# A change to a kernel

A Trainium2 kernel in raw Bass for eight cores. Each change is traced through the code before it is run; then its result is given, and at the end why.

## The inputs

From the reference program:

~~~python
kernel_name = 'mk_xattn_seq_d2_seqx_r4_d8e294'
~~~

The reference program's inputs, by name, type and shape, before any split over the cores:

~~~text
x: float32 [8, 256, 512]
ctx_2048: float32 [8, 256, 512]
L0_xattn_Wq: float32 [32, 256]
L0_xattn_bq: float32 [32]
L0_xattn_Wk: float32 [32, 256]
L0_xattn_bk: float32 [32]
L0_xattn_Wv: float32 [256, 256]
L0_xattn_bv: float32 [256]
L1_xattn_ln1_w: float32 [512]
L1_xattn_ln1_b: float32 [512]
L1_xattn_ln2_w: float32 [512]
L1_xattn_ln2_b: float32 [512]
L1_xattn_maa_x: float32 [512]
L1_xattn_maa_w1: float32 [512, 160]
L1_xattn_maa_w2: float32 [5, 32, 512]
L1_xattn_maa_stack: float32 [1, 5, 512]
L1_xattn_time_decay: float32 [512]
L1_xattn_td_w1: float32 [512, 64]
L1_xattn_td_w2: float32 [64, 512]
L1_xattn_u: float32 [32, 16, 1]
L1_xattn_Wr: float32 [512, 512]
L1_xattn_Wk: float32 [512, 512]
L1_xattn_Wv: float32 [512, 512]
L1_xattn_Wg: float32 [512, 512]
L1_xattn_Wo: float32 [512, 512]
L1_xattn_gn_w: float32 [512]
L1_xattn_gn_b: float32 [512]
L1_xattn_ffn_maa_k: float32 [512]
L1_xattn_ffn_maa_r: float32 [512]
L1_xattn_Wfk: float32 [512, 512]
L1_xattn_Wfr: float32 [512, 512]
L1_xattn_Wfv: float32 [512, 512]
~~~

## The kernel

This version passes the check below. Parts that the changes do not touch are left out, as marked.

~~~python
from contextlib import ExitStack
import concourse.bass as bass
from concourse import mybir
ALU = mybir.AluOpType
ACT = mybir.ActivationFunctionType
AX_X, AX_XY = mybir.AxisListType.X, mybir.AxisListType.XY
F32 = mybir.dt.float32
NCORES = 8
P = 128
TOK, E = 256, 512
NH = 2
T = TOK // NH
NT = E // P
DQ = 32
H, D = 32, 16
SL = E // P
G = D // SL
DM, DD = 32, 64
NMIX = 5
MIX_K, MIX_W, MIX_V, MIX_R, MIX_G = range(NMIX)
ROW = TOK + 1
# ... lines 22 to 28 stand in the diff
CROWS = GP * SL
NCH = SL * G // GP
NS = 6
# ... lines 32 to 34 left out
VECS = ["ln1_w", "ln1_b", "maa_x", "time_decay", "u", "gn_w", "gn_b", "ln2_w", "ln2_b", "ffn_k", "ffn_r"]
# ... lines 36 to 39 left out
CONST_W = MAA0 + NMIX * SL
# ... lines 41 to 49 stand in the diff
FILLS = {"load": 12, "shift": 4, "h": 2}
_INS = ["wqk", "bqk", "ctx", "x", "wv", "consts", "heads", "state", "maa_w1", "maa_w2", "td_w1", "td_w2",
        "Wv", "Wk", "Wr", "Wg", "Wo", "Wfk", "Wfr", "Wfv"]
def xattn_rwkv_kernel(nc, io, out_dram):
    with ExitStack() as ctx:
        def sb(name, *shape):
            return ctx.enter_context(nc.sbuf_tensor(name, list(shape), F32))
        def sem(name):
            return ctx.enter_context(nc.semaphore(name))
        states = sb("states", P, NS, CROWS, T)
# ... lines 60 to 63 left out
        wv = sb("wv", P, NH, TOK)
        consts = sb("consts", P, CONST_W)
        heads = sb("heads", P, HEADS_W)
# ... lines 67 to 74 stand in the diff
        ident = consts[:, IDENT0:IDENT0 + P]
        bv = consts[:, BV0:BV0 + NH]
        vecs = {n: consts[:, VEC0 + i * SL:VEC0 + (i + 1) * SL] for i, n in enumerate(VECS)}
        maa_stack = consts[:, MAA0:MAA0 + NMIX * SL].rearrange("p (f s) -> p f s", s=SL)
# ... lines 79 to 87 left out
        vT = sb("vT", P, NT, TOK)
# ... lines 89 to 92 left out
        x_res = sb("x_res", P, NH, E)
        xn = sb("xn", P, NH, E)
# ... lines 95 to 102 stand in the diff
        k_sb, v_sb, gate = (sb(n, P, SL, TOK) for n in ["k_sb", "v_sb", "gate"])
        w_tok1, k_mod = (x[:, :, :].rearrange("p a (c t) -> p (a c) t", t=TOK) for x in (x_in, ctx_in))
# ... lines 105 to 116 stand in the diff
        xn2 = xn
        xc, sx2 = xa, sx
# ... lines 119 to 124 left out
        bank = [ctx.enter_context(nc.psum_tensor(f"bank{i}", [P, 512], F32)) for i in range(8)]
        reduce_bank, head_bank, wo_bank, xcT_bank, fill_bank = bank[3], bank[4], bank[7], bank[6], bank[7]
        decay_bank = (bank[5], bank[1])
        var_of, rstd_of = xcT_bank[:, 0:T], xcT_bank[:, T:2 * T]
# ... lines 129 to 134 left out
        def slots(ps):
            return ps[:, :].rearrange("p (s t) -> p s t", t=T)
        def toks(h):
            return slice(h * T, (h + 1) * T)
# ... lines 139 to 144 left out
        w_qk, ctx_landed, w_bqk, w_v0, w_const, w_heads, w_state, w_mix = (sem(n) for n in [
# ... lines 146 to 148 left out
        spread_ready = sem("spread_ready")
        vrep_landed = [sem(f"vrep{gp}_landed") for gp in range(G // GP)]
        out_stored = sem("out_stored")
        consts_set = sem("consts_set")
# ... lines 153 to 156 left out
        attnT_ready = [sem(f"attnT{n}_ready") for n in range(NT)]
# ... lines 158 to 167 stand in the diff
        tw_ready, rate_ready, decay_ready, first_decay_ready = sem("tw_ready"), sem("rate_ready"), sem("decay_ready"), sem("first_decay_ready")
        w_ready, pair_decay_ready, pair_decay0_ready = sem("w_ready"), sem("pair_decay_ready"), sem("pair_decay0_ready")
        k_ready, v_ready, k_second_ready = sem("k_ready"), sem("v_ready"), sem("k_second_ready")
        k_first0_ready, k_first_ready = sem("k_first0_ready"), sem("k_first_ready")
        gate_ready, gate_w_ready = sem("gate_ready"), sem("gate_w_ready")
        pool_kv_ready, added, pool_added = sem("pool_kv_ready"), sem("added"), sem("pool_added")
        kv_ready, row0_ready, scanned, prod_ready, reduced = (sem(n) for n in [
            "kv_ready", "row0_ready", "scanned", "prod_ready", "reduced"])
        bonus_ready, bonus_filled, bonus_v_ready = sem("bonus_ready"), sem("bonus_filled"), sem("bonus_v_ready")
        uk_ready = sem("uk_ready")
# ... lines 178 to 184 stand in the diff
        shift_diff_ready, shift_filled, sx2_first_ready = sem("shift_diff_ready"), sem("shift_filled"), sem("sx2_first_ready")
# ... lines 186 to 188 left out
        fk1_filled = sem("fk1_filled")
# ... lines 190 to 196 stand in the diff
        KEYS_READY = (2, 3)
        def drained(h, use):
# ... lines 199 to 204 left out
            if use == "m2":
                return (xm_ready[MIX_V], 1) if h > 0 else (slot_mixed, SL)
            if use == "td2" and h == 0:
# ... lines 208 to 215 stand in the diff
            return bank[FRONT_BANKS[h, use]]
        def filled(h, use):
            return AT[h, use] + 1
# ... lines 219 to 225 stand in the diff
            s, gp = divmod(c, G // GP)
            v_rows = vrep[:, gp * GP:(gp + 1) * GP, :, toks(h)].rearrange("p g s t -> p (g s) t")
            k_row = k_mod[:, s, toks(h)].unsqueeze(1).to_broadcast([P, CROWS, T])
            return products_of(h, c)[:, :, :], v_rows, k_row
# ... lines 230 to 234 left out
        def _(sp):
            def load(dst, src, s):
                sp.dma_start(dst, src).then_inc(s, 16)
# ... lines 238 to 243 left out
            load(consts[:], io["consts"], w_const)
            load(w_proj["Wv"][:], io["Wv"], w_landed["Wv"])
# ... lines 246 to 252 stand in the diff
                load(w_proj[n][:], io[n], w_landed[n])
            load(heads[:], io["heads"], w_heads)
# ... lines 255 to 260 left out
            for g in range(G):
                for to in range(G):
                    sp.dma_start(vrep[H * to:H * (to + 1), g, :, toks(1)], v_sb[H * g:H * (g + 1), :, toks(1)]).then_inc(vrep_landed[g // GP], 16)
            for h in range(NH):
                for c, cols in enumerate(FV_COLS):
                    sp.wait_ge(out_ready, h * len(FV_COLS) + c + 1)
# ... lines 267 to 273 stand in the diff
            def fill(n, idle=fill_bank):
# ... lines 275 to 321 left out
            def claim(h, use):
                ps = FRONT_BANKS[h, use]
                before = [u for u in FRONT[:AT[h, use]] if FRONT_BANKS[u] == ps]
                if before:
                    pe.wait_ge(*drained(*before[-1]))
                return bank[ps]
# ... lines 328 to 333 left out
            def front_w1_first():
                pe.wait_ge(w_mix, W_MIX)
                ps = claim(0, "w1")
                for s in range(SL):
# ... lines 338 to 369 stand in the diff
                        if early:
                            last.then_inc(slot_filled, 1)
                        if s == SL - 1:
                            last.then_inc(front_filled, 1)
            def first_values():
                for s in range(SL):
                    pe.wait_ge(values_centred, s + 1)
                    pe.wait_ge(xv_ready, s + 1)
                    for o in range(SL):
# ... lines 379 to 383 left out
                        if s == SL - 1:
                            last.then_inc(front_filled, 1)
            def project(h, use, name, f, outs=range(SL), last_part=True):
# ... lines 387 to 395 stand in the diff
                pe.wait_ge(v_ready, SL)
                ps = claim(0, f"spread{g}")
                for to in range(G):
                    last = mm(ps[H * to:H * (to + 1), :], ident[:, H * g:H * (g + 1)], v_sb[:, :, toks(0)], start=True, stop=True)
                last.then_inc(front_filled, 1)
# ... lines 401 to 414 stand in the diff
                pe.wait_ge(v_ready, SL + 1)
# ... lines 416 to 445 left out
            def back_residual(h):
                if h > 0:
                    pe.wait_ge(xr2_ready, h * SL)
                pe.wait_ge(gate_ready, 1)
                pe.wait_ge(x_mid_ready, h + 1)
# ... lines 451 to 457 stand in the diff
                    pe.wait_ge(normed, SL + s + 1 if h > 0 else SL)
                    last = mm(wo_bank[:, :], yw[:, s, toks(h)], w_tok["Wo"][:, s, :], start=False, stop=(s == SL - 1))
# ... lines 460 to 524 left out
            mix(0, MIX_V, MIX_W, MIX_K, MIX_R)
# ... lines 526 to 542 stand in the diff
            mix(1, MIX_W, MIX_R)
            project(1, "k", "Wk", MIX_K)
# ... lines 545 to 556 stand in the diff
            project(1, "g", "Wg", MIX_G, range(0, 1), last_part=False)
# ... lines 558 to 582 left out
        def _(dve):
# ... lines 584 to 634 left out
            def front_ln(h):
# ... lines 636 to 638 left out
                v.bn_aggr(ln_mv[:, h, :], ln_stat[:, h, :]).then_inc(mv_ready, 1)
                if h == 0:
                    return
# ... lines 642 to 650 stand in the diff
                dve.wait_ge(w_const, 16)
                dve.wait_ge(xa_prev_ready, 1)
                for s in range(SL):
                    now = xa[:, s, h * T + 1:(h + 1) * T + 1]
                    dve.wait_ge(xa_ready, s + 1)
                    v.tensor_tensor(sx[:, s, toks(h)], xa[:, s, h * T:(h + 1) * T], now, ALU.subtract).then_inc(sx_ready, 1)
                    dve.wait_ge(sx_ready, s + 1)
# ... lines 658 to 673 stand in the diff
                    if s in VALUE_SLOT_BANK:
# ... lines 675 to 682 left out
            def first_decay():
                dve.wait_ge(w_ready, 1)
                v.tensor_tensor(pair_decay[:, 0, 0, 1:T1], firsts(w_tok1[:, 0:1, toks(0)])[:, 0, :], seconds(w_tok1[:, 0:1, toks(0)])[:, 0, :], ALU.mult).then_inc(pair_decay0_ready, 1)
                dve.wait_ge(xm_ready[MIX_R], 1)
                dve.wait_ge(pair_decay0_ready, 1)
                v.tensor_copy(decay_rows(0), pair_decay[:, 0, 0, :].unsqueeze(1).to_broadcast([P, SROWS, T1])).then_inc(first_decay_ready, 1)
# ... lines 689 to 706 left out
            def wkv_receptance(h):
# ... lines 708 to 711 left out
                v.tensor_tensor(seconds(ps), seconds(ps), firsts(w_tok1[:, :, toks(h)]), ALU.mult).then_inc(r_mod_ready, 1)
            def wkv_bonus_v(h):
# ... lines 714 to 731 stand in the diff
                dve.wait_ge(row0_ready, 1 + h * (c // 2 + 1))
                if h * NCH + c < DVE_KV:
# ... lines 734 to 744 left out
            def wkv_prod(h, c, n=1):
# ... lines 746 to 748 left out
                r_row = slots(front_bank(h, "r"))[:, s, :].rearrange("p (m e) -> p m e", e=2).unsqueeze(1).to_broadcast([P, n * CROWS, HT, 2])
                freed = h * NCH + c + n - 1 - NS
                if freed >= 0:
                    dve.wait_ge(reduced, freed // (G // GP) + 1)
                st = pairs[:, c:c + n, :, 0:HT].rearrange("p b r m -> p (b r) m").unsqueeze(3).to_broadcast([P, n * CROWS, HT, 2])
# ... lines 754 to 776 stand in the diff
                        scale.then_inc(normed, 1)
                        continue
# ... lines 779 to 784 stand in the diff
# ... lines 785 to 810 left out
            def back_out(h):
                dve.wait_ge(th_ffn_ready, h + 1)
                for c, cols in enumerate(FV_COLS):
# ... lines 814 to 817 left out
                    v.scalar_tensor_tensor(x_res[:, h, cols], th_ffn[:, h, cols], 0.5, x_res[:, h, cols], ALU.mult, ALU.add).then_inc(out_ready, 1)
            v.memset(ones[:, :], 1.0).then_inc(consts_set, 1)
# ... lines 820 to 825 stand in the diff
# ... lines 826 to 831 left out
# ... lines 832 to 846 stand in the diff
            mix(1, MIX_K)
# ... lines 848 to 860 stand in the diff
            decay_of_pairs(1)
# ... lines 862 to 875 stand in the diff
# ... lines 876 to 894 left out
        def _(act):
# ... lines 896 to 918 left out
            def first_std():
                act.wait_ge(mv_ready, 1)
                a(ln_var[:, 0:1], ln_mv[:, 0, 1:2], ACT.Sqrt, bias=eps_col[:, 0:1]).then_inc(first_std_ready, 1)
            def front_xa(h):
                act.wait_ge(front_filled, filled(h, "xnT"))
# ... lines 924 to 941 stand in the diff
                    act.wait_ge(w_ready, 2)
                a(rate[:, s, :], slots(front_bank(h, "td2"))[:, s, :], ACT.Exp, bias=vecs["time_decay"][:, s:s + 1]).then_inc(rate_ready, 1)
# ... lines 944 to 946 left out
            def td_decay(h, s):
                n = h * SL + s
                act.wait_ge(pair_decay_ready, h + 1)
                if n == 1:
                    act.wait_ge(k_second_ready, KEYS_READY[0])
# ... lines 952 to 966 stand in the diff
                    act.wait_ge(front_filled, filled(0, f"v{o}"))
                    a(v_sb[:, o, toks(0)], front_bank(0, f"v{o}")[:, 0:T], ACT.Copy).then_inc(v_ready, 1)
# ... lines 969 to 973 left out
            def front_gate(h):
                act.wait_ge(front_filled, filled(h, "g"))
                a(gate[:, :, toks(h)], slots(front_bank(h, "g")), ACT.Silu).then_inc(gate_ready, 1)
            def gate_affine(h):
                act.wait_ge(gate_ready, h + 1)
# ... lines 979 to 985 stand in the diff
                act.wait_ge(stat2_ready, h + 1)
                a(x_res[:, h, :], wo_bank[:, :], ACT.Copy).then_inc(x1_ready, 1)
            def back_square(h):
                act.wait_ge(reduced, (h + 1) * SL)
                for q in range(0, SL, PAIR):
# ... lines 991 to 996 stand in the diff
# ... lines 997 to 1022 left out
            def back_kk(h):
# ... lines 1024 to 1029 left out
                for o in range(SL):
                    act.wait_ge(fk1_filled, o + 1)
                    a(kk[h][:, o, :], fk_bank[o][:, 0:T], ACT.Relu).then_inc(relu_ready, 1)
                    act.wait_ge(relu_ready, 1 + o + 1)
                    a(kk[h][:, o, :], kk[h][:, o, :], ACT.Square).then_inc(kk_ready, 1)
            def back_th(h):
                act.wait_ge(fr_filled, h + 1)
                act.wait_ge(weighted, NH)
                a(th_ffn[:, h, :], fr_bank[h][:, :], ACT.Tanh, scale=0.5).then_inc(th_ffn_ready, 1)
            attention_inputs()
            attention_exp(0)
            attention_exp(1)
# ... lines 1042 to 1049 left out
            bring_sqrt()
# ... lines 1051 to 1056 stand in the diff
            td_rate(0, 0)
            td_token(0, slice(0, 1))
            keys(0, "k0", slice(0, 1))
            spread(1)
# ... lines 1061 to 1072 stand in the diff
            td_decay(0, 2)
# ... lines 1074 to 1079 left out
                td_rate(1, s)
# ... lines 1081 to 1091 stand in the diff
            back_x1(0)
# ... lines 1093 to 1106 left out
        def _(pool):
            g_ = nc.gpsimd
# ... lines 1109 to 1118 left out
            def row0(c):
                pool.wait_ge(prod_ready, c + 2)
                g_.tensor_copy(pairs[:, c:c + 2, :, 0], pairs[:, c:c + 2, :, HT]).then_inc(row0_ready, 1)
# ... lines 1122 to 1126 left out
            def products(h, c):
                s, gp = divmod(c, G // GP)
                if h == 0 and s == 0:
                    pool.wait_ge(k_first0_ready, 1)
                    pool.wait_ge(k_second_ready, 1)
                else:
                    pool.wait_ge(k_first_ready, h + 1)
                    pool.wait_ge(k_second_ready, KEYS_READY[h])
                if h == 0:
# ... lines 1136 to 1142 stand in the diff
            def add(h, c):
                pool.wait_ge(pool_kv_ready, h * NCH + c + 1 - DVE_KV)
                if h > 0:
                    pool.wait_ge(row0_ready, 1 + c // 2 + 1)
                g_.tensor_tensor(*add_operands(h, c), ALU.add).then_inc(pool_added, 1)
# ... lines 1148 to 1150 left out
            def first_token():
# ... lines 1152 to 1157 left out
                for i, x in enumerate([xk2, xr2]):
                    g_.tensor_tensor(x[:, :, 0], ffn_first[:, 1 + i, :], xc[:, :, 1], ALU.add).then_inc(first_added, 1)
            def receptance_add():
# ... lines 1161 to 1171 stand in the diff
                g_.tensor_scalar(exp_n[:, n, :], exp_n[:, n, :], sum_inv[:, n:n + 1], 1.0, ALU.mult, ALU.mult).then_inc(attn_ready, 1)
# ... lines 1173 to 1177 left out
            pool.wait_ge(v0_filled, NT)
# ... lines 1179 to 1201 stand in the diff
def kernel(**inputs):
    import numpy as np
# ... lines 1204 to 1206 left out
    def t(name):
        return np.asarray(inputs[name])
    def channels(w, axis):
        shape = w.shape
        w = w.reshape(shape[:axis] + (H, G, SL) + shape[axis + 1:]).swapaxes(axis, axis + 1)
        return w.reshape(shape[:axis] + (P, SL) + shape[axis + 1:])
# ... lines 1213 to 1216 left out
    pre0, pre1 = "L0_xattn_", "L1_xattn_"
# ... lines 1218 to 1221 left out
    arrays = {
        "wqk": np.concatenate([by_partition(t(pre0 + "Wq").T), by_partition(t(pre0 + "Wk").T)], axis=2),
        "bqk": np.concatenate([np.stack([t(pre0 + "bq"), t(pre0 + "bk")], axis=1)] * (P // DQ), axis=0),
        "wv": by_partition(t(pre0 + "Wv").T),
# ... lines 1226 to 1232 stand in the diff
    for n in ["Wo", "Wfr", "Wfv"]:
        arrays[n] = channels(t(pre1 + n).T, 0)
# ... lines 1235 to 1239 left out
    for core in range(NCORES):
        c = context[core]
        states = c[2:2 + D].reshape(H, G, SL * D).swapaxes(0, 1).reshape(P, SL * D)
# ... lines 1243 to 1245 left out
    io = {n: nc.dram_tensor(f"in_{n}", given[0][f"in_{n}"].shape, _mybir.dt.from_np(given[0][f"in_{n}"].dtype), kind="ExternalInput").ap() for n in _INS}
# ... lines 1247 to 1250 left out
~~~

## The check

Each version is built for the chip and then run in the instruction-level simulator with its race detector on. The run must end, and the outputs must be finite and agree with the reference within bounds. A version can fail by a data race, a semaphore race, a deadlock, NaN or inf, wrong values, a read of memory that it has not written, or a refusal by the build. The simulator fills memory that was never written with NaN and refuses most reads of bytes that still belong to an earlier tile.

## Change 1, to the kernel above

~~~diff
--- before.py
+++ after.py
@@ -22,7 +22,7 @@
 HROW = T + 1
 HT = T // 2
 T1 = HT + 1
-DVE_KV = 2
+DVE_KV = 1
 SROWS = 4
 PAIR = 2
 GP = 2
@@ -41,9 +41,9 @@
 HEADS_W = H + 2 * P
 STATE_W = SL * D + 2 * SL
 FRONT_BANKS = {(0, "xnT"): 0, (0, "w1"): 1, (0, "m2"): 2, (0, "m1"): 6, (0, "m0"): 0, (0, "m3"): 5, (0, "v0"): 1, (0, "v1"): 3, (0, "v2"): 4, (0, "v3"): 7,
-               (0, "td1"): 2, (0, "spread0"): 1, (0, "td2"): 2, (0, "k0"): 6, (0, "spread1"): 3, (0, "td2s"): 2, (1, "xnT"): 0, (0, "spread2"): 4, (0, "spread3"): 6,
-               (0, "k"): 1, (0, "w1b"): 6, (1, "w1"): 0, (0, "m4"): 6, (1, "m2"): 2, (1, "m0"): 0, (0, "r"): 7, (1, "v"): 4,
-               (1, "m1"): 2, (1, "m3"): 0, (1, "k"): 3, (1, "td1"): 2, (1, "td2"): 0, (0, "g"): 6, (1, "r"): 2, (1, "m4"): 0, (1, "g"): 0, (0, "fk"): 0}
+               (0, "td1"): 2, (0, "spread0"): 1, (0, "td2"): 2, (0, "k0"): 6, (0, "spread1"): 3, (0, "td2s"): 2, (0, "m4"): 7, (1, "xnT"): 0, (0, "spread2"): 4,
+               (0, "spread3"): 6, (0, "k"): 1, (1, "w1"): 0, (1, "m2"): 2, (1, "m0"): 0, (0, "r"): 7, (1, "v"): 4,
+               (1, "m1"): 2, (1, "m3"): 0, (1, "k"): 3, (1, "td1"): 2, (1, "td2"): 0, (1, "m4"): 6, (0, "g"): 0, (1, "r"): 2, (1, "g"): 0, (0, "fk"): 0}
 FRONT = list(FRONT_BANKS)
 VALUE_SLOT_BANK = {0: 4, 1: 7}
 AT = {use: i for i, use in enumerate(FRONT)}
@@ -67,8 +67,8 @@
         state_in = sb("state_in", P, STATE_W)
         maa_w1 = sb("maa_w1", P, SL, NMIX * DM)
         maa_w2a = sb("maa_w2a", P, SL, P)
-        low_rank = sb("low_rank", DD + DM, SL, P)
-        td_w2, maa_w2b = low_rank[0:DD], low_rank[DD:DD + DM]
+        low_rank = sb("low_rank", DD + DM + 1, SL, P)
+        td_w2, maa_w2b = low_rank[0:DD], low_rank[DD:DD + DM + 1]
         td_w1 = sb("td_w1", P, SL, DD)
         w_proj = {n: sb(n, P, SL, SL, P) for n in ["Wr", "Wk", "Wv", "Wg", "Wfk"]}
         w_tok = {n: sb(n, P, SL, E) for n in ["Wo", "Wfr", "Wfv"]}
@@ -95,8 +95,8 @@
         ln_stat, ln_mv, ln_var, ln_rstd = sb("ln_stat", P, NH, 6), sb("ln_mv", P, NH, 2), sb("ln_var", P, NH), sb("ln_rstd", P, NH)
         xa, sx = sb("xa", P, SL, ROW), sb("sx", P, SL, TOK)
         h_a = sb("h_a", P, TOK)
-        low_act = sb("low_act", DD + DM, TOK)
-        tw, h_b = low_act[0:DD], low_act[DD:DD + DM]
+        low_act = sb("low_act", DD + DM + 1, TOK)
+        tw, h_b = low_act[0:DD], low_act[DD:DD + DM + 1]
         xm = [sb(f"xm{f}", P, SL, T) for f in range(NMIX)]
         xx = xm[MIX_G]
         rate = inv_diag
@@ -105,12 +105,12 @@
         pair_decay = sb("pair_decay", P, NH, SL, T1)
         bonus, bonus_v2 = exp_T[:, 0:2, :].rearrange("p a n -> p (a n)")[:, 0:SL * (T + HT)].rearrange("p (s t) -> p s t", t=T + HT), exp_sum[:, 0:SL * HT].rearrange("p (s t) -> p s t", t=HT)
         xx1 = exp_sum[:, :].rearrange("p (s t) -> p s t", t=T)
-        products_now = sb("products_now", P, CROWS, T)
+        products_now = [sb("products_now", P, CROWS, T)[:, :, :], vT[:, :, :].rearrange("p m (a t) -> p (m a) t", t=T)]
         vrep = sb("vrep", P, G, SL, TOK)
         exp_n = vrep[:, 0:2, :, :].rearrange("p g s t -> p (g s t)").rearrange("p (n m) -> p n m", m=E)
         gate_b = gate
         bonus_v = exp_T[:, 2:4, :].rearrange("p a (c t) -> p (a c) t", t=TOK)
-        sq, rstd = vT, wv[:, 0, :]
+        sq, rstd = xn[:, :, :].rearrange("p a (c t) -> p (a c) t", t=TOK), wv[:, 0, :]
         gate_w, yw = th_ffn[:, :, :].rearrange("p a (c t) -> p (a c) t", t=TOK), bonus_v
         ln2_stat, ln2_mv, ln2_var, ln2_rstd = sb("ln2_stat", P, NH, 6), sb("ln2_mv", P, NH, 2), sb("ln2_var", P, NH), sb("ln2_rstd", P, NH)
         ln2_neg_mean, ln2_shift = sb("ln2_neg_mean", P, 1), sb("ln2_shift", P, 1)
@@ -158,10 +158,10 @@
         attn_filled, x_mid_ready = sem("attn_filled"), sem("x_mid_ready")
         front_filled = sem("front_filled")
         stat_ready, mv_ready, lvar_ready, lrstd_ready, xn_ready = (sem(n) for n in ["stat_ready", "mv_ready", "lvar_ready", "lrstd_ready", "xn_ready"])
-        first_std_ready = sem("first_std_ready")
+        first_std_ready, neg_mean_ready, mean_scaled = sem("first_std_ready"), sem("neg_mean_ready"), sem("mean_scaled")
         xa_prev_ready = sem("xa_prev_ready")
-        xa_ready, sx_ready, sx1_ready, sx1_scaled, xx1_ready = (sem(n) for n in ["xa_ready", "sx_ready", "sx1_ready", "sx1_scaled", "xx1_ready"])
-        xx_ready, ha_ready, hb_ready = sem("xx_ready"), sem("ha_ready"), [sem(f"hb{h}_ready") for h in range(NH)]
+        xa_ready, sx_ready, sx1_ready, xx1_ready = (sem(n) for n in ["xa_ready", "sx_ready", "sx1_ready", "xx1_ready"])
+        xx_ready, ha_ready = sem("xx_ready"), sem("ha_ready")
         mixed = [sem(f"mixed{f}") for f in range(NMIX)]
         xm_ready = [sem(f"xm{f}_ready") for f in range(NMIX)]
         slot_filled, slot_mixed, xv_ready = sem("slot_filled"), sem("slot_mixed"), sem("xv_ready")
@@ -178,7 +178,7 @@
         bonus_cross_ready, r_mod_ready = sem("bonus_cross_ready"), sem("r_mod_ready")
         sq_ready, var_filled, gstd_ready, grstd_ready = (sem(n) for n in ["sq_ready", "var_filled", "gstd_ready", "grstd_ready"])
         weighted, normed, gated, wo_filled, x1_ready = (sem(n) for n in ["weighted", "normed", "gated", "wo_filled", "x1_ready"])
-        gate_b_ready, slot_scaled = sem("gate_b_ready"), sem("slot_scaled")
+        gate_b_ready, slot_scaled, affine_ready = sem("gate_b_ready"), sem("slot_scaled"), sem("affine_ready")
         value_summed, value_mean_ready, values_centred, state_summed = sem("value_summed"), sem("value_mean_ready"), sem("values_centred"), sem("state_summed")
         xr2_scaled = sem("xr2_scaled")
         scaled, ffn_vecs_ready, first_scaled, first_added = sem("scaled"), sem("ffn_vecs_ready"), sem("first_scaled"), sem("first_added")
@@ -190,7 +190,7 @@
         xcT_filled, xc_ready, sx2_ready, xk2_ready, xr2_ready = (sem(n) for n in ["xcT_filled", "xc_ready", "sx2_ready", "xk2_ready", "xr2_ready"])
         relu_ready, kk_ready, fr_filled, th_ffn_ready, fv_filled, gated_ffn, out_ready = (sem(n) for n in [
             "relu_ready", "kk_ready", "fr_filled", "th_ffn_ready", "fv_filled", "gated_ffn", "out_ready"])
-        DRAINED = {"xnT": (xa_ready, SL), "w1": (ha_ready, 1), "w1b": (hb_ready[0], 1), "k0": (k_second_ready, 1), "r": (prod_ready, NCH),
+        DRAINED = {"xnT": (xa_ready, SL), "w1": (ha_ready, 1), "k0": (k_second_ready, 1), "r": (prod_ready, NCH),
                    "td1": (tw_ready, 1), "td2": (rate_ready, SL), "g": (gate_ready, 1), "fk": (relu_ready, 1)}
         DRAINED.update({f"m{f}": (xm_ready[f], 1) for f in range(NMIX)})
         DRAINED.update({f"spread{g}": (spread_ready, g + 1) for g in range(G)})
@@ -208,8 +208,6 @@
                 return rate_ready, 1
             if use == "td2s":
                 return rate_ready, SL
-            if use == "w1" and h > 0:
-                return hb_ready[1], 1
             s, per = DRAINED[use]
             return s, (h + 1) * per
         def front_bank(h, use):
@@ -219,7 +217,8 @@
         def buf(h, c):
             return (h * NCH + c) % NS
         def products_of(h, c):
-            return states[:, c, :, :] if h * NCH + c < DVE_KV else products_now
+            n = h * NCH + c
+            return states[:, c, :, :] if n < DVE_KV else products_now[n % 2]
         def decay_rows(n):
             return decay_bank[n % 2][:, 0:SROWS * T1].rearrange("p (a t) -> p a t", t=T1)
         def kv_operands(h, c):
@@ -246,7 +245,7 @@
             load(state_in[:], io["state"], w_state)
             load(maa_w1[:], io["maa_w1"], w_mix)
             load(maa_w2a[:], io["maa_w2"][0:P, :, :], w_mix)
-            load(maa_w2b, io["maa_w2"][P:P + DM, :, :], w_mix)
+            load(maa_w2b, io["maa_w2"][P:P + DM + 1, :, :], w_mix)
             load(td_w1[:], io["td_w1"], w_mix)
             load(td_w2, io["td_w2"], w_mix)
             for n in ["Wk", "Wr"]:
@@ -267,7 +266,7 @@
                     sp.dma_start(out_dram[toks(h), cols], x_res[:, h, cols]).then_inc(out_stored, 16)
             sp.wait_ge(out_stored, 16 * NH * len(FV_COLS))
         W_MIX = 16 * 5
-        CONSTS_SET = 4
+        CONSTS_SET = 5
         @block.tensor
         def _(pe):
             mm = nc.tensor.matmul
@@ -338,32 +337,19 @@
                     pe.wait_ge(xx_ready, s + 1)
                     last = mm(ps[:, 0:T], maa_w1[:, s, 0:P], xx[:, s, :], start=(s == 0), stop=(s == SL - 1))
                 last.then_inc(front_filled, 1)
-            def front_w1_gate():
-                ps = claim(0, "w1b")
-                for s in range(SL):
-                    last = mm(ps[DD:DD + DM, 0:T], maa_w1[:, s, P:NMIX * DM], xx[:, s, :], start=(s == 0), stop=(s == SL - 1))
-                last.then_inc(front_filled, 1)
             def front_w1(h):
-                pe.wait_ge(w_mix, W_MIX)
                 ps = claim(h, "w1")
-                pe.wait_ge(xx1_ready, 1)
-                for s in range(SL):
-                    mm(ps[:, 0:T], maa_w1[:, s, 0:P], xx1[:, s, :], start=(s == 0), stop=(s == SL - 1))
-                for s in range(SL):
-                    last = mm(ps[DD:DD + DM, T:2 * T], maa_w1[:, s, P:NMIX * DM], xx1[:, s, :], start=(s == 0), stop=(s == SL - 1))
+                for s in range(SL):
+                    pe.wait_ge(xx1_ready, s + 1)
+                    last = mm(ps[:, 0:T], maa_w1[:, s, 0:P], xx1[:, s, :], start=(s == 0), stop=(s == SL - 1))
                 last.then_inc(front_filled, 1)
             def mix(h, *group):
-                if MIX_G in group:
-                    pe.wait_ge(hb_ready[h], 1)
-                else:
-                    pe.wait_ge(ha_ready, h + 1)
-                if h > 0:
-                    pe.wait_ge(hb_ready[1], 1)
+                pe.wait_ge(ha_ready, h + 1)
                 ps = [slots(claim(h, f"m{f}")) for f in group]
                 for s in range(SL):
                     for f, of in zip(group, ps):
                         lo = f * DM % P
-                        w2, hid = (maa_w2a, h_a) if f * DM < P else (maa_w2b, h_b)
+                        w2, hid = maa_w2a, h_a
                         early = (h, f) == (0, MIX_V) and s in VALUE_SLOT_BANK
                         into = bank[VALUE_SLOT_BANK[s]][:, 0:T] if early else of[:, s, :]
                         last = mm(into, w2[lo:lo + DM, s, :], hid[lo:lo + DM, toks(h)], start=True, stop=True)
@@ -387,9 +373,10 @@
                 pe.wait_ge(w_landed[name], 16)
                 pe.wait_ge(xm_ready[f], h + 1 if f != MIX_V else 1)
                 ps = slots(claim(h, use))
+                x = xm[MIX_V] if (h, f) == (1, MIX_G) else xm[f]
                 for o in outs:
                     for s in range(SL):
-                        last = mm(ps[:, o, :], w_proj[name][:, s, o, :], xm[f][:, s, :], start=(s == 0), stop=(s == SL - 1))
+                        last = mm(ps[:, o, :], w_proj[name][:, s, o, :], x[:, s, :], start=(s == 0), stop=(s == SL - 1))
                 if last_part:
                     last.then_inc(front_filled, 1)
             def spread(g):
@@ -401,14 +388,25 @@
             def td_hidden(h):
                 pe.wait_ge(xm_ready[MIX_W], h + 1)
                 ps = claim(h, "td1")
-                for s in range(SL):
-                    last = mm(ps[0:DD, 0:T], td_w1[:, s, :], xm[MIX_W][:, s, :], start=(s == 0), stop=(s == SL - 1))
+                mixing_input = xx if h == 0 else xx1
+                for s in range(SL):
+                    mm(ps[0:DD, 0:T], td_w1[:, s, :], xm[MIX_W][:, s, :], start=(s == 0), stop=(s == SL - 1))
+                    last = mm(ps[DD:DD + DM, 0:T], maa_w1[:, s, P:NMIX * DM], mixing_input[:, s, :], start=(s == 0), stop=(s == SL - 1))
                 last.then_inc(front_filled, 1)
-            def td_out(h, use="td2", slots_of=range(SL)):
+            def first_decay():
+                pe.wait_ge(tw_ready, 1)
+                ps = slots(claim(0, "td2"))
+                mm(ps[:, 0, :], td_w2[:, 0, :], tw[:, toks(0)], start=True, stop=True).then_inc(front_filled, 1)
+            def decay_and_gate(h):
                 pe.wait_ge(tw_ready, h + 1)
-                ps = slots(claim(h, use))
-                for s in slots_of:
-                    last = mm(ps[:, s, :], td_w2[:, s, :], tw[:, toks(h)], start=True, stop=True)
+                use, slots_of = ("td2s", range(1, SL)) if h == 0 else ("td2", range(SL))
+                ps, of_gate = slots(claim(h, use)), slots(claim(h, "m4"))
+                for s in range(SL):
+                    if s in slots_of:
+                        decay = mm(ps[:, s, :], td_w2[:, s, :], tw[:, toks(h)], start=True, stop=True)
+                        if s == SL - 1:
+                            decay.then_inc(front_filled, 1)
+                    last = mm(of_gate[:, s, :], maa_w2b[:, s, :], h_b[:, toks(h)], start=True, stop=True)
                 last.then_inc(front_filled, 1)
             def wkv_bonus(h):
                 pe.wait_ge(w_heads, 16)
@@ -451,7 +449,7 @@
                 mm(wo_bank[:, :], ident, x_res[:, h, :], start=True, stop=False)
             def back_bias(h, slots_of, cols=slice(0, E)):
                 pe.wait_ge(w_landed["Wo"], 16)
-                pe.wait_ge(gate_b_ready, (h + 1) * SL)
+                pe.wait_ge(gate_b_ready, SL)
                 token_sum(wo_bank, gate_b[:, :, toks(h)], w_tok["Wo"], slots_of, False, False, cols)
             def back_wo(h):
                 for s in range(SL):
@@ -526,17 +524,15 @@
             first_values()
             td_hidden(0)
             spread(0)
-            td_out(0, "td2", range(0, 1))
+            first_decay()
             project(0, "k0", "Wk", MIX_K, range(0, 1))
             spread(1)
-            td_out(0, "td2s", range(1, SL))
+            decay_and_gate(0)
             front_xnT(1)
             spread(2)
             spread(3)
             project(0, "k", "Wk", MIX_K, range(1, SL))
-            front_w1_gate()
             front_w1(1)
-            mix(0, MIX_G)
             mix(1, MIX_V, MIX_K)
             project(0, "r", "Wr", MIX_R)
             project(1, "v", "Wv", MIX_V)
@@ -545,12 +541,11 @@
             wkv_bonus(0)
             td_hidden(1)
             wkv_reduce(0, 0)
-            td_out(1)
+            decay_and_gate(1)
             wkv_bonus_out(0)
             project(0, "g", "Wg", MIX_G)
             wkv_reduce(0, 1)
             project(1, "r", "Wr", MIX_R)
-            mix(1, MIX_G)
             wkv_reduce(0, 2)
             wkv_reduce(0, 3)
             back_residual(0)
@@ -642,9 +637,8 @@
                 dve.wait_ge(mv_ready, h + 1)
                 v.tensor_scalar(ln_var[:, h:h + 1], ln_mv[:, h, 1:2], EPS, None, ALU.add).then_inc(lvar_ready, 1)
             def front_ln_apply(h):
-                if h == 0:
-                    dve.wait_ge(first_std_ready, 1)
-                    v.reciprocal(ln_rstd[:, 0:1], ln_var[:, 0:1]).then_inc(lrstd_ready, 1)
+                dve.wait_ge(first_std_ready, 1)
+                v.reciprocal(ln_rstd[:, 0:1], ln_var[:, 0:1]).then_inc(lrstd_ready, 1)
                 dve.wait_ge(lrstd_ready, h + 1)
                 normalise(xn, h, ln_mv[:, h, 0:1], ln_rstd[:, h:h + 1], xn_ready)
             def front_tokens(h):
@@ -658,16 +652,28 @@
                     v.scalar_tensor_tensor(xx[:, s, :], sx[:, s, toks(h)], vecs["maa_x"][:, s:s + 1], now, ALU.mult, ALU.add).then_inc(xx_ready, 1)
             def mix(h, f):
                 if h > 0:
-                    dve.wait_ge(sx1_ready, 1)
+                    dve.wait_ge(sx1_ready, SL)
                 ps = slots(front_bank(h, f"m{f}"))
                 dve.wait_ge(front_filled, filled(h, f"m{f}"))
                 for s in range(SL):
                     v.scalar_tensor_tensor(ps[:, s, :], ps[:, s, :], maa_stack[:, f, s:s + 1], sx[:, s, toks(h)], ALU.add, ALU.mult).then_inc(mixed[f], 1)
                 done = h + 1 if f != MIX_V else 1
                 dve.wait_ge(mixed[f], done * SL)
-                if (h, f) == (1, MIX_G):
-                    dve.wait_ge(front_filled, filled(0, "g"))
                 v.tensor_tensor(xm[f][:, :, :], ps, xa[:, :, h * T + 1:(h + 1) * T + 1], ALU.add).then_inc(xm_ready[f], 1)
+            def mix_gate(h):
+                if h > 0:
+                    dve.wait_ge(sx1_ready, SL)
+                    dve.wait_ge(front_filled, filled(1, "v"))
+                ps = slots(front_bank(h, "m4"))
+                dve.wait_ge(front_filled, filled(h, "m4"))
+                v.tensor_tensor(ps, ps, sx[:, :, toks(h)], ALU.mult).then_inc(mixed[MIX_G], 1)
+                dve.wait_ge(mixed[MIX_G], h + 1)
+                to = xm[MIX_G] if h == 0 else xm[MIX_V]
+                v.tensor_tensor(to[:, :, :], ps, xa[:, :, h * T + 1:(h + 1) * T + 1], ALU.add).then_inc(xm_ready[MIX_G], 1)
+            def second_input():
+                for s in range(SL):
+                    dve.wait_ge(sx1_ready, s + 1)
+                    v.scalar_tensor_tensor(xx1[:, s, :], sx[:, s, toks(1)], vecs["maa_x"][:, s:s + 1], xa[:, s, T + 1:2 * T + 1], ALU.mult, ALU.add).then_inc(xx1_ready, 1)
             def mix_values():
                 x, ps = xm[MIX_V], slots(front_bank(0, "m2"))
                 for s in range(SL):
@@ -714,18 +720,21 @@
                 dve.wait_ge(bonus_filled, h + 1)
                 if h > 0:
                     dve.wait_ge(reduced, SL)
+                dve.wait_ge(front_filled, filled(1, "td1"))
                 c_row = head_bank[:, 0:T].unsqueeze(1).to_broadcast([P, SL, T])
                 v.tensor_tensor(bonus_v[:, :, toks(h)], v_sb[:, :, toks(h)], c_row, ALU.mult).then_inc(bonus_v_ready, 1)
                 c_row = head_bank[:, T:T + HT].unsqueeze(1).to_broadcast([P, SL, HT])
                 v.tensor_tensor(bonus_v2[:, :, :], firsts(v_sb[:, :, toks(h)]), c_row, ALU.mult).then_inc(bonus_v_ready, 1)
-            def wkv_kv(h, c):
-                s, gp = divmod(c, G // GP)
+            def first_products():
                 dve.wait_ge(k_second_ready, 1)
                 dve.wait_ge(k_first0_ready, 1)
-                dve.wait_ge(spread_ready, GP * (gp + 1))
-                v.tensor_tensor(*kv_operands(h, c), ALU.mult).then_inc(kv_ready, 1)
+                k_row = k_mod[:, 0, toks(0)].unsqueeze(1).to_broadcast([P, SL, T])
+                dve.wait_ge(spread_ready, 1)
+                v.tensor_tensor(states[:, 0, 0:SL, :], vrep[:, 0, :, toks(0)], k_row, ALU.mult).then_inc(kv_ready, 1)
+                dve.wait_ge(front_filled, filled(0, "spread1"))
+                v.tensor_tensor(states[:, 0, SL:2 * SL, :], slots(front_bank(0, "spread1")), k_row, ALU.mult).then_inc(kv_ready, 1)
             def wkv_add(h, c):
-                dve.wait_ge(kv_ready, c + 1)
+                dve.wait_ge(kv_ready, GP)
                 v.tensor_tensor(*add_operands(h, c), ALU.add).then_inc(added, 1)
             def wkv_scan(h, c):
                 n = h * SL + c // (G // GP)
@@ -754,23 +763,22 @@
                 out = states[:, buf(h, c):buf(h, c) + n, :, :].rearrange("p b r (m e) -> p (b r) m e", e=2)
                 v.tensor_tensor(out, st, r_row, ALU.mult).then_inc(prod_ready, n)
             def back_weight(h):
-                dve.wait_ge(gate_w_ready, (h + 1) * SL)
+                dve.wait_ge(gate_w_ready, SL)
                 dve.wait_ge(reduced, (h + 1) * SL)
                 dve.wait_ge(sq_ready, (h + 1) * SL)
                 v.tensor_tensor(yw[:, :, toks(h)], slots(reduce_bank), gate_w[:, :, toks(h)], ALU.mult).then_inc(weighted, 1)
             def back_scale(h):
                 dve.wait_ge(gstd_ready, h + 1)
+                if h == 0:
+                    v.reciprocal(rstd[:, toks(0)], rstd[:, toks(0)]).then_inc(grstd_ready, 1)
+                    dve.wait_ge(grstd_ready, 1)
+                    r_row = rstd[:, toks(0)].unsqueeze(1).to_broadcast([P, SL, T])
+                    v.tensor_tensor(yw[:, :, toks(0)], slots(reduce_bank), r_row, ALU.mult).then_inc(scaled, 1)
+                    return
                 v.reciprocal(rstd_of, rstd[:, toks(h)]).then_inc(grstd_ready, 1)
                 dve.wait_ge(grstd_ready, h + 1)
-                dve.wait_ge(weighted, h + 1)
-                if h == 0:
-                    r_row = rstd_of.unsqueeze(1).to_broadcast([P, SL, T])
-                    v.tensor_tensor(slots(reduce_bank), yw[:, :, toks(h)], r_row, ALU.mult).then_inc(scaled, 1)
-                    dve.wait_ge(scaled, 1)
-                    dve.wait_ge(gate_b_ready, SL)
-                    v.tensor_tensor(yw[:, :, toks(h)], slots(reduce_bank), gate_b[:, :, toks(h)], ALU.add).then_inc(normed, SL)
-                    return
-                dve.wait_ge(gate_b_ready, NH * SL)
+                dve.wait_ge(weighted, 1)
+                dve.wait_ge(gate_b_ready, SL)
                 for s in range(SL):
                     scale = v.tensor_tensor(yw[:, s, toks(h)], yw[:, s, toks(h)], rstd_of, ALU.mult)
                     if s == 0:
@@ -779,6 +787,10 @@
                     scale.then_inc(slot_scaled, 1)
                     dve.wait_ge(slot_scaled, s)
                     v.tensor_tensor(yw[:, s, toks(h)], yw[:, s, toks(h)], gate_b[:, s, toks(h)], ALU.add).then_inc(normed, 1)
+            def back_gate():
+                dve.wait_ge(gate_ready, 1)
+                dve.wait_ge(affine_ready, SL)
+                v.tensor_tensor(yw[:, :, toks(0)], slots(reduce_bank), gate[:, :, toks(0)], ALU.mult).then_inc(normed, SL)
             def back_ln(h):
                 dve.wait_ge(wo_filled, h + 1)
                 v.bn_stats(ln2_stat[:, h, :], wo_bank[:, :]).then_inc(stat2_ready, 1)
@@ -820,6 +832,7 @@
             v.memset(eps_col[:, :], EPS).then_inc(consts_set, 1)
             v.memset(half_neg[:, :], -0.5).then_inc(consts_set, 1)
             v.memset(pair_decay[:, :, :, 0:1], 0.0).then_inc(consts_set, 1)
+            v.memset(low_act[DD + DM:DD + DM + 1, :], 1.0).then_inc(consts_set, 1)
             dve.wait_ge(consts_set, CONSTS_SET)
             key_weights()
             attention()
@@ -832,15 +845,14 @@
             mix_values()
             mix(0, MIX_W)
             mix(0, MIX_K)
-            front_ln_apply(1)
             mix(0, MIX_R)
             first_decay()
             first_key()
-            wkv_kv(0, 0)
+            first_products()
             wkv_add(0, 0)
             wkv_scan(0, 0)
-            wkv_kv(0, 1)
-            wkv_add(0, 1)
+            second_input()
+            mix_gate(0)
             decay_of_pairs(0)
             wkv_scan(0, 1)
             mix(1, MIX_V)
@@ -848,13 +860,13 @@
             wkv_bonus(0)
             wkv_receptance(0)
             wkv_scan(0, 2)
-            mix(0, MIX_G)
             wkv_scan(0, 3)
             mix(1, MIX_W)
             wkv_prod(0, 0, 2)
             mix(1, MIX_R)
             wkv_bonus_v(0)
             wkv_prod(0, 2, 2)
+            mix_gate(1)
             wkv_scan(0, 4)
             wkv_scan(0, 5)
             wkv_prod(0, 4, 2)
@@ -862,14 +874,13 @@
             wkv_scan(0, 6)
             wkv_scan(0, 7)
             wkv_prod(0, 6, 2)
-            mix(1, MIX_G)
             wkv_bonus(1)
             wkv_receptance(1)
             wkv_scan(1, 0)
             wkv_scan(1, 1)
-            back_weight(0)
             back_scale(0)
             wkv_prod(1, 0, 2)
+            back_gate()
             wkv_scan(1, 2)
             back_ln(0)
             wkv_scan(1, 3)
@@ -924,18 +935,22 @@
                 ps = slots(front_bank(h, "xnT"))
                 for s in range(SL):
                     a(xa[:, s, h * T + 1:(h + 1) * T + 1], ps[:, s, :], ACT.Identity, bias=vecs["ln1_b"][:, s:s + 1], scale=vecs["ln1_w"][:, s:s + 1]).then_inc(xa_ready, 1)
+            def front_apply():
+                act.wait_ge(mv_ready, NH)
+                a(ln2_neg_mean[:, :], ln_mv[:, 1, 0:1], ACT.Copy, scale=-1.0).then_inc(neg_mean_ready, 1)
+                act.wait_ge(neg_mean_ready, 1)
+                act.wait_ge(lrstd_ready, NH)
+                a(ln2_shift[:, :], ln2_neg_mean[:, :], ACT.Copy, scale=ln_rstd[:, 1:2]).then_inc(mean_scaled, 1)
+                act.wait_ge(mean_scaled, 1)
+                a(xn[:, 1, :].rearrange("p (s g h) -> p h g s", s=SL, g=G), x_res[:, 1, :].rearrange("p (h g s) -> p h g s", s=SL, g=G),
+                  ACT.Identity, bias=ln2_shift[:, 0:1], scale=ln_rstd[:, 1:2]).then_inc(xn_ready, 1)
             def front_h(h):
                 act.wait_ge(front_filled, filled(h, "w1"))
                 ps = front_bank(h, "w1")
                 a(h_a[:, toks(h)], ps[:, 0:T], ACT.Tanh).then_inc(ha_ready, 1)
-                if h > 0:
-                    a(h_b[:, toks(h)], ps[DD:DD + DM, T:2 * T], ACT.Tanh).then_inc(hb_ready[1], 1)
-            def front_h_gate():
-                act.wait_ge(front_filled, filled(0, "w1b"))
-                a(h_b[:, toks(0)], front_bank(0, "w1b")[DD:DD + DM, 0:T], ACT.Tanh).then_inc(hb_ready[0], 1)
             def td_hidden(h):
                 act.wait_ge(front_filled, filled(h, "td1"))
-                a(tw[:, toks(h)], front_bank(h, "td1")[0:DD, 0:T], ACT.Tanh).then_inc(tw_ready, 1)
+                a(low_act[0:DD + DM, toks(h)], front_bank(h, "td1")[0:DD + DM, 0:T], ACT.Tanh).then_inc(tw_ready, 1)
             def td_rate(h, s):
                 act.wait_ge(front_filled, filled(h, "td2s" if h == 0 and s > 0 else "td2"))
                 if h > 0:
@@ -952,15 +967,13 @@
                 if n >= 2:
                     act.wait_ge(scanned, (n - 1) * (G // GP) * GP)
                 a(decay_rows(n), pair_decay[:, h, s, :].unsqueeze(1).to_broadcast([P, SROWS, T1]), ACT.Copy).then_inc(decay_ready, 1)
-            def shift_scale():
-                act.wait_ge(sx1_ready, 1)
-                for s in range(SL):
-                    a(xx1[:, s, :], sx[:, s, toks(1)], ACT.Copy, scale=vecs["maa_x"][:, s:s + 1]).then_inc(sx1_scaled, 1)
             def evacuate(h, use, dst, ready):
                 act.wait_ge(front_filled, filled(h, use))
                 a(dst[:, :, toks(h)], slots(front_bank(h, use)), ACT.Copy).then_inc(ready, 1)
             def spread(g):
                 act.wait_ge(front_filled, filled(0, f"spread{g}"))
+                if g == 1:
+                    act.wait_ge(kv_ready, GP)
                 a(vrep[:, g, :, toks(0)], slots(front_bank(0, f"spread{g}")), ACT.Copy).then_inc(spread_ready, 1)
             def first_values():
                 for o in range(SL):
@@ -979,7 +992,7 @@
                 act.wait_ge(front_filled, filled(1, "w1"))
                 for s in range(SL):
                     a(gate_w[:, s, toks(h)], gate[:, s, toks(h)], ACT.Copy, scale=vecs["gn_w"][:, s:s + 1]).then_inc(gate_w_ready, 1)
-                act.wait_ge(gate_w_ready, (h + 1) * SL)
+                act.wait_ge(gate_w_ready, SL)
                 for s in range(SL):
                     a(gate_b[:, s, toks(h)], gate[:, s, toks(h)], ACT.Copy, scale=vecs["gn_b"][:, s:s + 1]).then_inc(gate_b_ready, 1)
             def back_x1(h):
@@ -991,6 +1004,10 @@
                     a(sq[:, q:q + PAIR, toks(h)], slots(reduce_bank)[:, q:q + PAIR, :], ACT.Square).then_inc(sq_ready, PAIR)
             def bring_sqrt():
                 a(wait_col[:, :], eps_col[:, :], ACT.Sqrt)
+            def back_affine():
+                act.wait_ge(scaled, 1)
+                for s in range(SL):
+                    a(slots(reduce_bank)[:, s, :], yw[:, s, toks(0)], ACT.Identity, bias=vecs["gn_b"][:, s:s + 1], scale=vecs["gn_w"][:, s:s + 1]).then_inc(affine_ready, 1)
             def back_gstd(h):
                 act.wait_ge(var_filled, h + 1)
                 a(rstd[:, toks(h)], var_of, ACT.Sqrt, bias=eps_col[:, 0:1]).then_inc(gstd_ready, 1)
@@ -1051,6 +1068,7 @@
             first_std()
             front_xa(0)
             front_h(0)
+            front_apply()
             first_values()
             td_hidden(0)
             spread(0)
@@ -1061,12 +1079,10 @@
             front_xa(1)
             spread(2)
             spread(3)
-            shift_scale()
             for s in range(1, SL):
                 td_rate(0, s)
             td_token(0, slice(1, SL))
             keys(0, "k", slice(1, SL))
-            front_h_gate()
             front_h(1)
             td_decay(0, 1)
             bonus_keys(0, slice(0, SL))
@@ -1081,11 +1097,11 @@
             td_token(1, slice(0, SL))
             td_decay(1, 0)
             front_gate(0)
-            gate_affine(0)
             td_decay(1, 1)
             bring_sqrt()
             back_square(0)
             back_gstd(0)
+            back_affine()
             td_decay(1, 2)
             front_gate(1)
             gate_affine(1)
@@ -1136,7 +1152,7 @@
                     pool.wait_ge(spread_ready, GP * (gp + 1))
                 else:
                     pool.wait_ge(vrep_landed[gp], 16 * GP * G)
-                earlier = h * NCH + c - DVE_KV
+                earlier = h * NCH + c - DVE_KV - 1
                 if earlier > 0:
                     pool.wait_ge(pool_added, earlier)
                 g_.tensor_tensor(*kv_operands(h, c), ALU.mult).then_inc(pool_kv_ready, 1)
@@ -1161,11 +1177,9 @@
                 pool.wait_ge(xr2_scaled, SL)
                 g_.tensor_tensor(xr2[:, :, 1:T], xr2[:, :, 1:T], xc[:, :, 2:T + 1], ALU.add).then_inc(xr2_ready, SL)
             def front_shift():
-                pool.wait_ge(xa_ready, NH * SL)
-                g_.tensor_tensor(sx[:, :, toks(1)], xa[:, :, T:2 * T], xa[:, :, T + 1:2 * T + 1], ALU.subtract).then_inc(sx1_ready, 1)
-            def front_input():
-                pool.wait_ge(sx1_scaled, SL)
-                g_.tensor_tensor(xx1[:, :, :], xx1[:, :, :], xa[:, :, T + 1:2 * T + 1], ALU.add).then_inc(xx1_ready, 1)
+                for s in range(SL):
+                    pool.wait_ge(xa_ready, SL + s + 1)
+                    g_.tensor_tensor(sx[:, s, toks(1)], xa[:, s, T:2 * T], xa[:, s, T + 1:2 * T + 1], ALU.subtract).then_inc(sx1_ready, 1)
             pool.wait_ge(consts_set, CONSTS_SET)
             for n in range(NT):
                 pool.wait_ge(sum_inv_ready, n + 1)
@@ -1179,23 +1193,28 @@
             g_.tensor_tensor(shift_diff[:, 1:T], ident[:, 0:T - 1], ident[:, 1:T], ALU.subtract).then_inc(shift_diff_ready, 1)
             ffn_scales()
             front_shift()
-            front_input()
+            products(0, 1)
             keys(0)
-            for c in range(2, NCH):
+            products(0, 2)
+            add(0, 1)
+            for c in range(3, NCH):
                 products(0, c)
-                add(0, c)
+                add(0, c - 1)
             keys(1)
-            for c in range(0, 6):
+            products(1, 0)
+            add(0, NCH - 1)
+            row0(0)
+            for c in range(1, 6):
                 products(1, c)
-                if c % 2 == 0:
-                    row0(c)
-                add(1, c)
+                add(1, c - 1)
+                if c % 2 == 1:
+                    row0(c + 1)
+            add(1, 5)
             ln_power(0, ln2_var, ln2_rstd, lvar2_ready, lrstd2_ready)
             products(1, 6)
-            row0(6)
+            products(1, 7)
             add(1, 6)
             first_token()
-            products(1, 7)
             add(1, 7)
             receptance_add()
             ln_power(1, ln2_var, ln2_rstd, lvar2_ready, lrstd2_ready)
@@ -1226,7 +1245,7 @@
         "consts": np.concatenate([np.eye(P, dtype=np.float32), by_partition(t(pre0 + "bv").reshape(TOK, 1))[:, :, 0]] + [column[n] for n in VECS] + [stack], axis=1),
         "heads": np.concatenate([same_head[:, 0:H], same_head, same_head * np.float32(1.0 / D)], axis=1),
         "maa_w1": channels(t(pre1 + "maa_w1"), 0),
-        "maa_w2": channels(t(pre1 + "maa_w2").reshape(NMIX * DM, E), 1).transpose(0, 2, 1),
+        "maa_w2": channels(np.concatenate([t(pre1 + "maa_w2").reshape(NMIX * DM, E), t(pre1 + "maa_stack").reshape(NMIX, E)[MIX_G:]], axis=0), 1).transpose(0, 2, 1),
         "td_w1": channels(t(pre1 + "td_w1"), 0),
         "td_w2": channels(t(pre1 + "td_w2"), 1).transpose(0, 2, 1),
     }
~~~

### Trace

1. Hunks in order.
   - `DVE_KV` goes from 2 to 1.
   - `FRONT_BANKS`: `w1b` is gone, (0,"m4") moves to bank 7, (1,"m4") to bank 6, (0,"g") to bank 0.
   - `low_rank` and `low_act` get 97 rows, the last one a bias row.
   - `products_now` becomes two buffers, the second in `vT`. `sq` moves onto `xn`.
   - Semaphores: `neg_mean_ready`, `mean_scaled` and `affine_ready` are new; `sx1_scaled` and `hb_ready` go.
   - The `maa_w2` load has 33 rows; `CONSTS_SET` is 5.
   - PE: the gate hidden rows join `td_hidden`; `first_decay` and `decay_and_gate` replace `td_out`; `back_bias` waits for `SL`.
   - DVE: `mix_gate`, `second_input`, `first_products` and `back_gate` are new; `back_scale(0)` is rewritten; the call `back_weight(0)` is removed.
   - ACT: `front_apply` and `back_affine` are new; `gate_affine(0)` is removed.
   - Pool: products run one ahead of adds; the shift is per slot.
   - Host: one `maa_stack` row is appended to `maa_w2`.

2. Bias row. `low_act[96:97]` is set to 1.0 by DVE, the fifth `consts_set`. ACT writes only `low_act[0:DD + DM]`, rows 0 to 95. The weight slice `[P:P + DM + 1]` is rows 128 to 160, and the host array has 160+1 rows. `maa_w2b` and `h_b` both start at partition 64 with 33 rows. The shapes agree.

3. Do the two interleaved groups in `td_hidden` clear each other? Outputs are partitions 0 to 63 and 64 to 95 of one bank, that is, quadrants 0-1 and quadrant 2. The Trainium skill's PSUM page states that `first_mm` clears per bank and quadrant written, and that groups in different quadrants are independent. Both sums survive.

4. Fill order against `FRONT`. PE issues td1, spread0, td2, k0, spread1, then td2s at s=3 and m4 after it, xnT(1), spread2, spread3, k, w1(1), m2(1), m0(1), r, v(1), m1(1), m3(1), k(1), td1(1), td2(1), m4(1), g(0), r(1). This equals the dictionary order. Bank 7: m4(0) follows v3, and r then waits for `xm_ready[4]` at 1. Bank 6: m4(1) waits for spread3, `spread_ready` 4. Bank 0: g(0) waits for `rate_ready` 8.

5. Aliases of the gate path. `xx` is `xm[MIX_G]`; `mix_gate(0)` waits for the m4 fill, which is behind the td1 matmuls that read `xx`. `mix_gate(1)` writes `xm[MIX_V]` after `filled(1, "v")`, and `project` picks that tile for (1, MIX_G). `bonus_v2` lies on `xx1` in `exp_sum`; the added wait on `filled(1, "td1")` holds that write back.

6. Product buffers. For n = 8h+c, `earlier` is n-2. n=2 waits for nothing; n=3 waits for `pool_added` 1, which is add n=1, the last user of buffer 1. n=8 waits for 6: the h=0 loop ends with `add(0, 6)`, so the count is 6. n=9 waits for 7, after `add(0, 7)`. n=15 waits for 13, which is `add(1, 5)`, issued before it. `add(1, 0)` needs `row0_ready` 2, from `row0(0)`; `add(1, 2)` needs 3, from `row0(2)`; `add(1, 4)` needs 4, from `row0(4)`. No cycle appears here.

7. `first_products` increments `kv_ready` twice. It reads spread1 from bank 3 while ACT `spread(1)` waits for `kv_ready` at `GP` = 2. ACT issues `keys(0, "k0", ...)` before `spread(1)`, so DVE's key waits do not sit behind that wait. Bank 3 has one reader at a time.

8. `front_apply`: xn = x·rstd + (−mean·rstd), with `mean_scaled` waited on before the bias is read. `lrstd_ready` 2 needs both halves. Where `front_ln(1)` and the call that raises `lrstd_ready` for half 1 stand is left out; the old program applied half 1 before `mix(0, MIX_R)`, so both exist.

9. `sq` on `xn`: `xn2 = xn`, so `back_square(1)` writes over the columns of `xn2` half 0. Pool runs `first_token()`, which reads `xc`, before `add(1, 7)`, and `reduced` 8 needs that add. The waits inside `first_token` are left out, so this is not fully closed from the printed lines.

10. Tail, half 0. `back_scale(0)` takes the reciprocal in place in `rstd`, writes `yw`, and increments `scaled` to 1. `back_affine` waits for 1, writes bank 3, and brings `affine_ready` to 4. `back_gate` waits for 4 and brings `normed` to 4. `back_gate` now stands after `wkv_prod(1, 0, 2)`; whether PE's first reduction of half 1 into bank 3 waits for `normed` is in left-out lines.

11. Counts of the removed calls. `gate_affine(0)` gone: `gate_w_ready` and `gate_b_ready` end at 4, and their waits in `back_weight`, `back_scale`, `gate_affine` and `back_bias` were lowered to `SL`. `back_weight(0)` gone: `weighted` is incremented only by `v.tensor_tensor(yw[:, :, toks(h)], ...).then_inc(weighted, 1)`. With one remaining call, for half 1, it ends at 1. The half-1 branch of `back_scale` was lowered to `dve.wait_ge(weighted, 1)`.

12. Is there another waiter on `weighted`? ACT's `back_th` has `act.wait_ge(weighted, NH)`, with NH = 2, and no hunk alters it. Could a left-out line add the missing increment? In the old program `back_scale(h)` waited for `weighted` at h+1, fitting one increment per half, and no hunk adds an increment. `scaled`, the half-0 signal, is a different semaphore.

13. Effect: `back_th(0)` waits for 2 while the total is 1. `th_ffn_ready` never reaches 1, DVE's `back_out(0)` stops at `dve.wait_ge(th_ffn_ready, h + 1)`, `out_ready` stays 0, and SP waits at `out_ready` and never stores. The stop occurs on every schedule.

14. Weighing: the gate path, banks, and product pipeline close. The `xn` overlap and bank 3 reuse are only possible faults behind left-out lines. The unmet `weighted` count is certain on the printed lines. The forecast is a hang in the feed-forward tail, with ACT waiting for `weighted` 2.

Verdict before the run: it deadlocks (chance of passing: 4 in 100).

### Result

The version deadlocked.

~~~text
DeadlockException: Deadlock detected!
simulate(): machine quiescent with 29 timeline(s) still parked — deadlock:
  core 0 I-1116: parked on SemWait { wait: SyncWait { sync_type: semaphore, id: 207, ant_name: Some("x1_ready"), wait_mode: sem_ge_imm, wait_value: Some(2), wait_reg: None }, receive_overhead_ns: 7 }
  core 0 I-1355: parked on SemWait { wait: SyncWait { sync_type: semaphore, id: 203, ant_name: Some("weighted"), wait_mode: sem_ge_imm, wait_value: Some(2), wait_reg: None }, receive_overhead_ns: 8 }
[cut]
~~~

## Trying a fix

Steps 11 to 13 found it: I-1355 is the `weighted` wait with `wait_value: Some(2)`, against one increment. I-1116 waits for `x1_ready` 2, likely behind it; the rest is cut. The wait guards `gate_w`, aliased onto `th_ffn`, whose only reader is now `back_weight(1)`, so 1 suffices.

~~~diff
--- before.py
+++ after.py
@@ -1052,5 +1052,5 @@
             def back_th(h):
                 act.wait_ge(fr_filled, h + 1)
-                act.wait_ge(weighted, NH)
+                act.wait_ge(weighted, 1)
                 a(th_ffn[:, h, :], fr_bank[h][:, :], ACT.Tanh, scale=0.5).then_inc(th_ffn_ready, 1)
             attention_inputs()
~~~

The one increment of `weighted` comes from `back_weight(1)`, the same read of `gate_w` that the old count of 2 named, so `back_th` still writes `th_ffn` only after it and the order of the overlap is kept. The patch adds no buffer and no count. What may remain is a fault that the hang hid: the reuse of bank 3 after `back_gate`, or `sq` on `xn`, both partly behind left-out lines. Passing is the likelier outcome. Chance of passing: 86 in 100.

The patched version passed the check.

The run confirms that the count of 1 can be met and that the check finds no race with it; the patched version was not run on a chip. The patch cures the fault and adds no order: `back_th` still waits for the read in `back_weight(1)`. It gives up no printed overlap and no part of the change. The place of `x1_ready` behind the wait was a guess at left-out lines. The remaining call `back_weight(1)` also stands in left-out lines; the patched run shows that the one count arrives.

## Why change 1 failed

A wait must not exceed the sum of the increments left for its semaphore; the rule comes from the code. Before the change `back_weight` ran once for each half, so NH matched both the increments and the reads of `gate_w`. A chip would hang too, since no instruction supplies the second count (not run).

The trace in hindsight. The forecast was right, and by the real cause. Steps 11 and 12 decided it.

Step 13 may be false in "DVE's `back_out(0)` stops at `dve.wait_ge(th_ffn_ready, h + 1)`". The message names a park on `x1_ready` at 2. If that park is DVE's, DVE stops there and not at the wait that step 13 names; neither the engine nor the lines around that wait are printed. That `th_ffn_ready` stays at 0 and nothing is stored still holds.

Steps 8, 9 and 10 rested in part on left-out lines. The `xn` overlap and the reuse of bank 3 are unchanged in the patched version, so the check found no race in either.

To carry over. When a change removes one of several calls that increment a semaphore, recount the total and compare it with every wait on that semaphore, including waits written with a constant in helpers that the change leaves alone. For each lowered wait, check that the remaining count still covers the last reader of the aliased buffer.
